# A change to a kernel

A Trainium2 kernel in raw Bass. Each change is traced through the code before it is run; then its result is given, and at the end why.

## The inputs

From the reference program:

~~~python
kernel_name = 'mk_prb_d2_jaxref_r8_f5b2c4'
~~~

The reference program's inputs, by name, type and shape:

~~~text
L0_attn_x: float32 [16, 256, 128]
L0_attn_Wq: float32 [128, 128]
L0_attn_Wk: float32 [128, 128]
L0_attn_Wv: float32 [128, 128]
L0_attn_Wo: float32 [128, 128]
L0_ffn_Wg: float32 [128, 8]
L0_ffn_bg: float32 [8]
L0_ffn_W1: float32 [8, 128, 512]
L0_ffn_b1: float32 [8, 512]
L0_ffn_W2: float32 [8, 512, 128]
L0_ffn_b2: float32 [8, 128]
L1_attn_w_qkv: float32 [128, 384]
L1_attn_w_proj: float32 [128, 128]
L1_attn_b_proj: float32 [128]
L1_ffn_W_r: float32 [128, 128]
L1_ffn_W_k: float32 [128, 128]
L1_ffn_W_v: float32 [128, 128]
L1_ffn_mu_r: float32 [128]
L1_ffn_mu_k: float32 [128]
~~~

## The kernel

This version passes the check below. Parts that the changes do not touch are left out, as marked.

~~~python
from contextlib import ExitStack
import numpy as np
import concourse.bass as bass
from concourse import mybir
P = 128
D = 128
H, DH = 16, 8
B, T = 16, 256
TOK = B * T
NT = TOK // P
GT = 4
NG = NT // GT
NE, HID, TOPK = 8, 512, 2
NC = HID // P
NS = TOK * TOPK // P + NE - 1
EPS_LN, EPS_DEN, EPS_GATE = 1e-5, 1e-6, 1e-8
BIG = 3.0e38
# ... lines 18 to 24 stand in the diff
    _at += _n
NCONST = _at
def constant_table():
    c = np.zeros((P, NCONST), np.float32)
    row, col = np.arange(P)[:, None], np.arange(P)[None, :]
    def put(name, a):
        lo, hi = CONSTS[name]
        c[:, lo:hi] = a
    put("ident", row == col)
# ... lines 34 to 40 stand in the diff
    ang = (np.arange(T, dtype=np.float32)[:, None] * inv[None, :].astype(np.float32)).astype(np.float32)
    cos, sin = np.cos(ang), np.sin(ang)
    cos = np.tile(np.concatenate([cos, cos], 1), (1, 2 * H))
    sin = np.tile(np.concatenate([sin, -sin], 1), (1, 2 * H))
    put("cos", cos.reshape(2, P, 2 * D).transpose(1, 0, 2).reshape(P, -1))
    put("sin", sin.reshape(2, P, 2 * D).transpose(1, 0, 2).reshape(P, -1))
    put("first", NE - np.arange(NE))
    put("tile_no", 1 + np.arange(NT))
    put("pair_no", 2 * row + np.arange(TOPK))
    put("slot_row", TOK * TOPK + 256 + row + P * np.arange(NS))
    return c
def build(nc, x_in, Wq, Wk, Wv, Wo, Wg, bg, W1, b1, W2, b2, w_qkv, w_proj, b_proj, W_r, W_k, W_v,
# ... lines 53 to 55 left out
    ds = bass.ds
    st = ExitStack()
    def sbuf(name, shape, dt=f32):
        return st.enter_context(nc.sbuf_tensor(name, shape, dt))
    def sem(name):
        return st.enter_context(nc.semaphore(name))
# ... lines 62 to 64 left out
    def const(name):
        lo, hi = CONSTS[name]
        return cst[:, lo:hi]
    ident = const("ident")
    x_sb = sbuf("x_sb", [P, NT, D])
    xn = [sbuf(f"xn{p}", [P, GT, D]) for p in range(2)]
# ... lines 71 to 76 left out
    wT = sbuf("wT", [P, 7, P])
    wg_sb = sbuf("wg_sb", [P, NE])
    wqkv2 = sbuf("wqkv2", [P, 3 * D])
    wproj = sbuf("wproj", [P, D])
    mu = sbuf("mu", [P, 2])
# ... lines 82 to 86 left out
    bias3 = sbuf("bias3", [3, NBIAS], bf16)
    ones_bf = sbuf("ones_bf", [P, P], bf16)
# ... lines 89 to 91 left out
    mv = [sbuf(f"mv{p}", [P, GT, 2]) for p in range(2)]
    ve = [sbuf(f"ve{p}", [P, GT]) for p in range(2)]
    rstd = [sbuf(f"rstd{p}", [P, GT]) for p in range(2)]
    mhalf = sbuf("mhalf", [P, GT])
    eps_ln = sbuf("eps_ln", [P, GT])
# ... lines 97 to 127 left out
    hid = [sbuf(f"hid{n}", [P, HID]) for n in range(2)]
    hidT = [sbuf(f"hidT{n}", [P, NC, P]) for n in range(2)]
    outer = [sbuf(f"outer{r}", [P, H * DH * DH])[:, :] for r in range(2)]
    cq = sbuf("cq", [P, H * DH * DH])[:, :]
    att = sbuf("att", [P, 5, D])
# ... lines 133 to 141 stand in the diff
    bias_in, bias_split, bias_rows = sem("bias_in"), sem("bias_split"), sem("bias_rows")
    small_ready, pool_const = sem("small_ready"), sem("pool_const")
    ln_stats, ln_mv, ve_ready, rstd_ready = sem("ln_stats"), sem("ln_mv"), sem("ve_ready"), sem("rstd_ready")
    xn_ready, xT_ps, xT_ready = sem("xn_ready"), sem("xT_ps"), sem("xT_ready")
    xn_saved = [sem("xn_saved0"), sem("xn_saved1")]
    lg_ps, lg_ready, qkv_ps, qkv_raw = sem("lg_ps"), sem("lg_ready"), sem("qkv_ps"), sem("qkv_raw")
    route, gate_in, gate_exp = sem("route"), sem("gate_in"), sem("gate_exp")
    rank_in, rank_ps = sem("rank_in"), sem("rank_ps")
    hot_half = sem("hot_half")
    hot_ready, tab_ps, exp_ready, idx_ready = sem("hot_ready"), sem("tab_ps"), sem("exp_ready"), sem("idx_ready")
    sine_ready, cosine_ready, rot_ready, phi_parts, phi_ready = (
        sem("sine_ready"), sem("cosine_ready"), sem("rot_ready"), sem("phi_parts"), sem("phi_ready"))
    xg_in = [sem(f"xg_in{n}") for n in range(NX)]
    xgT_ps, xgT_ready, up_ps, gelu_ready = sem("xgT_ps"), sem("xgT_ready"), sem("up_ps"), sem("gelu_ready")
    hT_ps, hT_ready, down_ps, ye_ready = sem("hT_ps"), sem("hT_ready"), sem("down_ps"), sem("ye_ready")
    ye_out = [sem(f"ye_out{n}") for n in range(NX)]
    outer_ready, cum_ps, cq_ready, num_ready, y_ready = (
        sem("outer_ready"), sem("cum_ps"), sem("cq_ready"), sem("num_ready"), sem("y_ready"))
    den_ready, rden_ready, yT_ps, yT_ready, o_ps, o_ready, x_attn = (
        sem("den_ready"), sem("rden_ready"), sem("yT_ps"), sem("yT_ready"), sem("o_ps"), sem("o_ready"), sem("x_attn"))
    ITS = NG // 2
    def after_first(it):
        return not (isinstance(it, int) and it == 0)
# ... lines 165 to 167 left out
    def stats1_vector(v, g, p):
        for k in range(GT):
            last = nc.vector.bn_stats(stats[p][:, k, :], x_sb[:, ds(g * GT + k, 1), :])
        last.then_inc(ln_stats, 1)
        wait_alone(v, ln_stats, g + 1)
        for k in range(GT):
            last = nc.vector.bn_aggr(mv[p][:, k, :], stats[p][:, k, :])
        last.then_inc(ln_mv, 1)
    def norm1_vector(v, g, p):
        v.wait_ge(rstd_ready, g + 1)
        if not (isinstance(g, int) and g < 2):
            v.wait_ge(xT_ps, g - 1)
            v.wait_ge(xn_saved[p], (g // 2) * 16)
        for k in range(GT):
            last = nc.vector.tensor_scalar(xn[p][:, k, :], x_sb[:, ds(g * GT + k, 1), :].rearrange("p a d -> p (a d)"),
                                           mv[p][:, k, 0:1], rstd[p][:, k:k + 1], ALU.subtract, ALU.mult)
        last.then_inc(xn_ready, 1)
    def rstd_pool(pool, g, p):
        pool.wait_ge(ln_mv, g + 1)
        nc.gpsimd.tensor_tensor(ve[p][:, :], mv[p][:, :, 1], eps_ln[:, :], ALU.add).then_inc(ve_ready, 1)
        pool.wait_ge(ve_ready, g + 1)
        nc.gpsimd.tensor_tensor(rstd[p][:, :], ve[p][:, :], mhalf[:, :], ALU.pow).then_inc(rstd_ready, 1)
    def xT_tensor(pe, g, p):
        pe.wait_ge(xn_ready, g + 1)
        if not (isinstance(g, int) and g < 2):
            pe.wait_ge(xT_ready, g - 1)
        for k in range(GT):
            last = nc.tensor.transpose(ps[p][:, k * P:(k + 1) * P], xn[p][:, k, :], ident)
        last.then_inc(xT_ps, 1)
    def project1_tensor(pe, g, p):
        pe.wait_ge(xT_ready, g + 1)
        if not (isinstance(g, int) and g < 2):
# ... lines 200 to 210 left out
    def xT_scalar(act, g, p):
# ... lines 212 to 214 left out
        nc.scalar.copy(xT[p][:, :, :].rearrange("p a b -> p (a b)"), ps[p]).then_inc(xT_ready, 1)
# ... lines 216 to 223 left out
    def ahead_by_one(eng, first, then, between=None):
# ... lines 225 to 248 left out
    def xg_transpose(pe, base, s, shared=None):
# ... lines 250 to 256 left out
        nc.tensor.transpose(ps[6][:, 0:P], xg[n][:, :], ident).then_inc(xgT_ps, 1)
# ... lines 258 to 286 left out
    def out_copy(act, base, s):
# ... lines 288 to 291 left out
        nc.scalar.copy(ye[n][:, :], ps[7][:, 0:D]).then_inc(ye_ready, 1)
    def xgT_copy(act, base, s):
# ... lines 294 to 297 left out
        nc.scalar.copy(xgT[p][:, :], ps[6][:, 0:P]).then_inc(xgT_ready, 1)
# ... lines 299 to 304 left out
    def hidT_copy(act, base, s):
# ... lines 306 to 309 left out
        nc.scalar.copy(hidT[p][:, :, :].rearrange("p a b -> p (a b)"), ps[5]).then_inc(hT_ready, 1)
    def expert_scalar(act, base, s, last=NS, between=None):
# ... lines 312 to 323 left out
    def sine(pool, b, p):
# ... lines 325 to 328 left out
        nc.gpsimd.tensor_tensor(rot_e[p][:, :].rearrange("p (t c) -> p t c", t=2), tiles_of(b),
                                const("sin").rearrange("p (t c) -> p t c", t=2), ALU.mult).then_inc(sine_ready, 1)
    def rotary(v, b, p):
        if not (isinstance(b, int) and b < 2):
            v.wait_ge(phi_ready, b - 1)
        nc.vector.tensor_tensor(rot[p][:, :].rearrange("p (t c) -> p t c", t=2), tiles_of(b),
                                const("cos").rearrange("p (t c) -> p t c", t=2), ALU.mult).then_inc(cosine_ready, 1)
# ... lines 336 to 342 left out
    def exp_relu(act, b, p):
        act.wait_ge(rot_ready, b + 1)
        nc.scalar.activation(rot_e[p][:, :], rot[p][:, :], ACT.Exp)
        nc.scalar.activation(rot[p][:, :], rot[p][:, :], ACT.Relu).then_inc(phi_parts, 1)
    def phi(v, b, p):
        v.wait_ge(phi_parts, b + 1)
        nc.vector.scalar_tensor_tensor(out=tiles_of(b), in0=rot_e[p][:, :].rearrange("p (t c) -> p t c", t=2), scalar=1.0,
                                       in1=rot[p][:, :].rearrange("p (t c) -> p t c", t=2),
                                       op0=ALU.min, op1=ALU.add).then_inc(phi_ready, 1)
    def attn_outer(v, b, r):
# ... lines 353 to 359 left out
        nc.vector.tensor_tensor(outer[r].rearrange("p (h d e) -> p h d e", d=DH, e=DH),
                                k.unsqueeze(3).broadcast_to([P, H, DH, DH]),
                                vv.unsqueeze(2).broadcast_to([P, H, DH, DH]), ALU.mult).then_inc(outer_ready, 1)
    def attn_cumsum(pe, b, r):
        i = b * 2 + r
        pe.wait_ge(outer_ready, i + 1)
        if not (isinstance(i, int) and i == 0):
            pe.wait_ge(cq_ready, i * 2)
        for half in range(2):
            cols = slice(half * 512, half * 512 + 512)
            nc.tensor.matmul(ps[half], const("tri_incl"), outer[r][:, cols], start=True, stop=(r == 0))
            if r:
                nc.tensor.matmul(ps[half], const("ones"), outer[0][:, cols], start=False, stop=True)
        last = nc.tensor.matmul(ps[2][:, 0:D], const("tri_incl"), qkv3[:, ds(i, 1), D:2 * D],
                                start=True, stop=(r == 0))
        if r:
            last = nc.tensor.matmul(ps[2][:, 0:D], const("ones"), qkv3[:, ds(i - 1, 1), D:2 * D],
                                    start=False, stop=True)
        last.then_inc(cum_ps, 1)
    def attn_apply(v, b, r):
        i = b * 2 + r
        q = qkv3[:, ds(i, 1), 0:D].rearrange("p a c -> p (a c)")
        v.wait_ge(cum_ps, i + 1)
        nc.vector.tensor_tensor(cqk, ps[2][:, 0:D], q, ALU.mult).then_inc(cq_ready, 1)
        for half in range(2):
            last = nc.vector.tensor_tensor(
                cq[:, half * 512:half * 512 + 512].rearrange("p (c e) -> p c e", e=DH),
                ps[half].rearrange("p (c e) -> p c e", e=DH),
                qkv3[:, ds(i, 1), half * 64:half * 64 + 64].rearrange("p a c -> p (a c)").unsqueeze(2).broadcast_to([P, 64, DH]),
                ALU.mult)
        last.then_inc(cq_ready, 1)
    def attn_divide(v, i):
        v.wait_ge(cq_ready, i * 2 + 1)
        nc.vector.tensor_reduce(den, cqk.rearrange("p (h d) -> p h d", d=DH), AX.X, ALU.add).then_inc(den_ready, 1)
# ... lines 394 to 396 left out
        nc.vector.reciprocal(rden, den).then_inc(rden_ready, 1)
        v.wait_ge(cq_ready, i * 2 + 2)
        nc.vector.tensor_reduce(num.rearrange("p (h e) -> p h e", e=DH),
                                cq.rearrange("p (h d e) -> p h e d", d=DH, e=DH), AX.X, ALU.add).then_inc(num_ready, 1)
        v.wait_ge(num_ready, i + 1)
        v.wait_ge(rden_ready, i + 1)
        if not (isinstance(i, int) and i == 0):
            v.wait_ge(yT_ps, i)
        nc.vector.tensor_tensor(y_tok.rearrange("p (h e) -> p h e", e=DH), num.rearrange("p (h e) -> p h e", e=DH),
                                rden.unsqueeze(2).broadcast_to([P, H, DH]), ALU.mult).then_inc(y_ready, 1)
    def attn_transpose(pe, i, j):
        pe.wait_ge(y_ready, i + 1)
        pe.wait_ge(xgT_ready, j)
        nc.tensor.transpose(ps[6][:, P:2 * P], y_tok, ident).then_inc(yT_ps, 1)
    def attn_project(pe, i, j):
        pe.wait_ge(yT_ready, i + 1)
        pe.wait_ge(ye_ready, j)
        nc.tensor.matmul(ps[7][:, 0:D], yT0, wT[:, 3, :], start=True, stop=True).then_inc(o_ps, 1)
    def attn_yT(act, i):
        act.wait_ge(yT_ps, i + 1)
        if not (isinstance(i, int) and i == 0):
            act.wait_ge(o_ps, i)
        nc.scalar.copy(yT0, ps[6][:, P:2 * P]).then_inc(yT_ready, 1)
    def attn_o(act, i):
        act.wait_ge(o_ps, i + 1)
        if not (isinstance(i, int) and i == 0):
            act.wait_ge(x_attn, i)
        nc.scalar.copy(o_tok, ps[7][:, 0:D]).then_inc(o_ready, 1)
    def attn_add(pool, i):
        pool.wait_ge(o_ready, i + 1)
        nc.gpsimd.tensor_tensor(x_sb[:, i, :], o_tok, x_sb[:, i, :], ALU.add).then_inc(x_attn, 1)
    at = [0]
    def view(n):
# ... lines 430 to 449 stand in the diff
        sem("x1_ready"), sem("ln2_stats"), sem("ln2_mv"), sem("ve2_ready"), sem("rstd2_ready"))
    x1_part = sem("x1_part")
    xn2_ready, xT2_ps, xT2_ready, mu_x, mixed = sem("xn2_ready"), sem("xT2_ps"), sem("xT2_ready"), sem("mu_x"), sem("mixed")
# ... lines 453 to 475 stand in the diff
                last = nc.vector.scalar_tensor_tensor(
                    out=xi, in0=ymoe[p][:, (n * TOPK + k) * D:(n * TOPK + k + 1) * D],
                    scalar=sel[k][:, ds(g * GT + n, 1)], in1=xi, op0=ALU.mult, op1=ALU.add)
            last.then_inc(x1_part if k == 0 else x1_ready, 1)
            wait_alone(v, x1_part if k == 0 else x1_ready, g + 1)
        for n in range(GT):
            last = nc.vector.bn_stats(stats[p][:, n, :], x_sb[:, ds(g * GT + n, 1), :])
        last.then_inc(ln2_stats, 1)
        wait_alone(v, ln2_stats, g + 1)
# ... lines 485 to 651 stand in the diff
    with nc.Block() as block:
        @block.sync
        def _(sp):
            for lo, n, s in ((0, 2 * GT, x_first), (2 * GT, NT - 2 * GT, x_rest)):
                sp.dma_start(x_sb[:, lo:lo + n, :],
                             x_in.rearrange("b t d -> (b t) d").rearrange("(n p) d -> p n d", p=P)[:, lo:lo + n, :]
                             ).then_inc(s, 16)
            def save(it):
                for p in range(2):
                    g = it * 2 + p
                    sp.wait_ge(xn_ready, g + 1)
                    sp.dma_start(xn_dram.rearrange("(n p) d -> p n d", p=P)[:, ds(g * GT, GT), :], xn[p][:, :, :]
                                 ).then_inc(xn_saved[p], 16)
            save(0)
            sp.dma_start(w1_sb[:, :, :], W1.rearrange("e f h -> f e h")).then_inc(late_in, 16)
            sp.dma_start(w2_sb[:, :, :], W2.rearrange("e (c p) f -> p (e c) f", p=P)).then_inc(late_in, 16)
            with sp.Fori(1, ITS) as it:
# ... lines 669 to 687 stand in the diff
            act.dma_start(cst[:, :], consts).then_inc(consts_in, 16)
            for n, w in enumerate((Wq, Wk, Wv, Wo, W_r, W_k, W_v)):
                act.dma_start(w_raw[:, n, :], w).then_inc(wts_in, 16)
            act.dma_start(wg_sb[:, :], Wg).then_inc(wts_in, 16)
            act.dma_start(bias_sp[:, 0:NE * HID // P], b1.rearrange("e h -> (e h)").rearrange("(p c) -> p c", p=P)).then_inc(bias_in, 16)
            act.dma_start(bias_sp[:, NE * HID // P:BIASP // P], b2.rearrange("e h -> (e h)").rearrange("(p c) -> p c", p=P)).then_inc(bias_in, 16)
            act.dma_start(bias_sp[:, BIASP // P:NBIAS // P], b_proj.rearrange("(p c) -> p c", p=P)).then_inc(bias_in, 16)
            act.dma_start(bg_sb[:, :], bg.rearrange("(a e) -> a e", a=1).broadcast_to([P, NE])).then_inc(bias_in, 16)
            act.dma_start(mu[:, 0:1], mu_r.rearrange("(p c) -> p c", p=P)).then_inc(bias_in, 16)
            act.dma_start(mu[:, 1:2], mu_k.rearrange("(p c) -> p c", p=P)).then_inc(bias_in, 16)
            act.dma_start(wqkv2[:, :], w_qkv).then_inc(late_in, 16)
# ... lines 699 to 705 stand in the diff
                for lo, hi in ((0, BIAS2), (BIAS2, BIASP), (BIASP, NBIAS)):
                    act.dma_start(bias3[n:n + 1, lo:hi].rearrange("a (p c) -> a p c", p=P),
                                  bias_part[:, n, lo // P:hi // P]).then_inc(bias_rows, 16)
            act.wait_ge(gate_in, 1)
            nc.scalar.activation(rt[3][:, :, :], rt[3][:, :, :], ACT.Exp).then_inc(gate_exp, 1)
# ... lines 711 to 713 left out
            def step(b, base, s, p):
                i = b * 2 + s // 2
                after = s % 2 == 1 and not (isinstance(i, int) and i == 0)
# ... lines 717 to 719 left out
                if s == 2 and not (isinstance(b, int) and b > B - 2):
# ... lines 721 to 724 left out
            with act.Fori(1, NFULL // 2 - 1) as bb:
# ... lines 726 to 730 left out
                    step(b, b * SPI, s, b % 2)
            j = NFULL * SPI
            expert_scalar(act, 0, j, between=lambda: attn_yT(act, NT - 1))
            attn_o(act, NT - 1)
# ... lines 735 to 748 stand in the diff
            nc.gpsimd.memset(eps_ln[:, :], EPS_LN).then_inc(pool_const, 1)
            pool.wait_ge(pool_const, 2)
            def rs(it):
                for p in range(2):
                    rstd_pool(pool, it * 2 + p, p)
            rs(0)
            with pool.Fori(1, ITS) as it:
# ... lines 756 to 760 left out
            for p in range(2):
                pool.wait_ge(xn_saved[p], 16 * ITS)
            for j in range(AHEAD):
                gather(pool, j)
            for j in range(NS):
                if j + AHEAD < NS:
                    gather(pool, j + AHEAD)
                scatter(pool, j)
                if j % SPI == SPI - 2 and j // SPI < NFULL:
                    if j // SPI + 2 < B:
# ... lines 771 to 781 stand in the diff
            pe.wait_ge(wts_in, 16 * 8)
            for n in range(7):
                last = nc.tensor.transpose(ps[4 + n // 4][:, (n % 4) * P:(n % 4 + 1) * P], w_raw[:, n, :], ident)
            last.then_inc(wT_ps, 1)
            pe.wait_ge(wT_ready, 2)
# ... lines 787 to 789 left out
            pe.wait_ge(lg_ready, NG)
            nc.tensor.matmul(ps[0][:, 0:NT * NE], tri_bf[:, :], m_bf[:, :, :].rearrange(flat), start=True, stop=False)
            nc.tensor.matmul(ps[0][:, 0:NT * NE], ones_bf[:, :], cex_bf[:, :, :].rearrange(flat), start=False, stop=True)
            nc.tensor.matmul(ps[1][:, 0:NE], ones_bf[:, :], cin_bf[:, :], start=True, stop=True).then_inc(rank_ps, 1)
# ... lines 794 to 803 left out
            with pe.Fori(1, ITS) as it:
# ... lines 805 to 811 left out
            def expert(reg, j):
                pe.reg_load(reg, slot_exp[0:1, ds(j, 1)])
# ... lines 814 to 825 left out
            def step(b, base, s):
                i = b * 2 + s // 2
                if s % 2 == 0:
                    o = i - 1 if not (isinstance(i, int) and i < 2) else None
                    expert_tensor(base, s, yT=o, o=o, between=lambda: attn_cumsum(pe, b, s // 2))
                elif isinstance(i, int) and i == 0:
# ... lines 832 to 839 left out
            with pe.Fori(1, NFULL) as b:
                for s in range(SPI):
                    step(b, b * SPI, s)
            j = NFULL * SPI
            expert_tensor(0, j, yT=NT - 1, o=NT - 1, between=lambda: attn_transpose(pe, NT - 1, j + 4))
            attn_project(pe, NT - 1, j + 1)
            expert_tensor(0, j + 1, yT=NT, o=NT)
# ... lines 847 to 860 stand in the diff
            v.wait_ge(consts_in, 16)
            nc.vector.tensor_copy(ones_bf[:, :], const("ones"))
            nc.vector.tensor_copy(tri_bf[:, :], const("tri_excl"))
            nc.vector.tensor_copy(iota_bf[:, :], const("iota")).then_inc(small_ready, 1)
# ... lines 865 to 867 left out
            TS(one_mu[:, :], mu[:, :], -1.0, 1.0, ALU.mult, ALU.add)
# ... lines 869 to 882 left out
            def per_tile(a):
                return a.unsqueeze(2).broadcast_to([P, NT, NE])
            def per_expert(a):
                return a.unsqueeze(1).broadcast_to([P, NT, NE])
            def row(n):
# ... lines 888 to 890 left out
            v.wait_ge(lg_ready, NG)
            done(TT(logits, lg[:, :, :], per_expert(bg_sb[:, :]), ALU.add))
            cur = logits
            for k in range(TOPK):
                done(RED(row(k), cur, AX.X, ALU.max))
                done(TT(A3[0], cur, per_tile(row(k)), ALU.is_equal))
                done(TT(A3[0], A3[0], per_expert(const("first")), ALU.mult))
                done(RED(row(2), A3[0], AX.X, ALU.max))
                done(TT(oh[k][:, :, :], per_expert(const("first")), per_tile(row(2)), ALU.is_equal))
                if k == 0:
                    TT(A3[3], logits, per_tile(row(0)), ALU.subtract).then_inc(gate_in, 1)
                    done(nc.vector.scalar_tensor_tensor(out=A3[1], in0=oh[0][:, :, :], scalar=-BIG, in1=logits,
                                                        op0=ALU.mult, op1=ALU.add))
                    cur = A3[1]
            done(TT(A3[0], oh[0][:, :, :], oh[1][:, :, :], ALU.add))
            nc.vector.tensor_copy(m_bf[:, :, :], A3[0])
            a, b_, sh = 0, 1, 1
            while sh < NT:
                nc.vector.tensor_copy(rt[b_][:, 0:sh, :], rt[a][:, 0:sh, :])
                done(TT(rt[b_][:, sh:, :], rt[a][:, sh:, :], rt[a][:, 0:NT - sh, :], ALU.add))
# ... lines 911 to 914 left out
            done(TS(e8[:, 0, :], ps[1][:, 0:NE], float(P - 1), None, ALU.add))
# ... lines 916 to 919 left out
            for sh in (1, 2, 4):
                nc.vector.tensor_copy(e8[:, b2_, 0:sh], e8[:, a_, 0:sh])
                done(TT(e8[:, b2_, sh:], e8[:, a_, sh:], e8[:, a_, 0:NE - sh], ALU.add))
# ... lines 923 to 936 left out
            def onehots(it):
                for p in range(2):
# ... lines 939 to 949 left out
                    for k in range(TOPK):
                        TT(hot_val[p][:, 0, k, :, :], hot_hi[p][:, k, :, :],
                           const("tile_no")[:, ds(g * GT, GT)].unsqueeze(2).broadcast_to([P, GT, NS]), ALU.mult)
                        last = TS(hot_val[p][:, 1, k, :, :], hot_hi[p][:, k, :, :], const("pair_no")[:, k:k + 1], None, ALU.mult)
                    last.then_inc(hot_ready, 1)
            onehots(0)
            with v.Fori(1, ITS) as it:
                onehots(it)
            done(TT(cmp8[:, :, :], const("iota")[:, 0:NS].unsqueeze(2).broadcast_to([P, NS, NE]),
                    ends.unsqueeze(1).broadcast_to([P, NS, NE]), ALU.is_ge))
            done(RED(tab[:, 0, :], cmp8[:, :, :], AX.X, ALU.add))
            done(TS(tab[:, 0, :], tab[:, 0, :], float(NE - 1), None, ALU.min))
            nc.vector.tensor_copy(slot_exp[:, :], tab[:, 0, :]).then_inc(exp_ready, 1)
            v.wait_ge(tab_ps, NG)
            done(TS(tab[:, 1, :], ps[2][:, 0:NS], float(2 * P), -float(2 * P), ALU.mult, ALU.add))
            TS(tab[:, 3, :], ps[2][:, 0:NS], 0.0, None, ALU.is_equal)
            done(TT(tab[:, 2, :], ps[2][:, NS:2 * NS], tab[:, 1, :], ALU.add))
            done(TT(tab[:, 3, :], tab[:, 3, :], const("slot_row"), ALU.mult))
            done(TT(tab[:, 3, :], tab[:, 3, :], tab[:, 2, :], ALU.add))
# ... lines 969 to 973 left out
            RED(row(5), A3[3], AX.X, ALU.add)
            TT(A3[1], A3[3], oh[0][:, :, :], ALU.mult)
            done(TT(A3[2], A3[3], oh[1][:, :, :], ALU.mult))
            RED(row(6), A3[1], AX.X, ALU.add)
            RED(row(7), A3[2], AX.X, ALU.add)
            done(nc.vector.reciprocal(row(8), row(5)))
            TT(row(6), row(6), row(8), ALU.mult)
            done(TT(row(7), row(7), row(8), ALU.mult))
            done(nc.vector.scalar_tensor_tensor(out=row(9), in0=row(6), scalar=EPS_GATE, in1=row(7), op0=ALU.add, op1=ALU.add))
            done(nc.vector.reciprocal(row(10), row(9)))
            TT(sel[0][:, :], row(6), row(10), ALU.mult)
            done(TT(sel[1][:, :], row(7), row(10), ALU.mult))
# ... lines 986 to 1005 left out
            with v.Fori(1, B // 2 - 1) as bb:
                for p in range(2):
                    batch(bb * 2 + p, p, 2)
            batch(B - 2, 0, 1)
            batch(B - 1, 1, 0)
# ... lines 1011 to 1031 stand in the diff
        'L1_ffn_W_k', 'L1_ffn_W_v', 'L1_ffn_mu_r', 'L1_ffn_mu_k']
def kernel(**inputs):
    import concourse.bacc as _bacc
    from concourse.bass_utils import run_bass_kernel_spmd as _run
    nc = _bacc.Bacc("TRN2", target_bir_lowering=False, num_devices=1)
    arrays, args = {}, []
    for name in _INS:
        a = np.ascontiguousarray(inputs[name])
# ... lines 1040 to 1043 left out
    out = nc.dram_tensor("out_0", (B, T, D), mybir.dt.float32, kind="ExternalOutput").ap()
# ... lines 1045 to 1047 left out
~~~

## The check

Each version is built for the chip and then run in the instruction-level simulator with its race detector on. The run must end, and the outputs must be finite and agree with the reference within bounds. A version can fail by a data race, a semaphore race, a deadlock, NaN or inf, wrong values, a read of memory that it has not written, or a refusal by the build. The simulator fills memory that was never written with NaN and refuses most reads of bytes that still belong to an earlier tile.

## Change 1, to the kernel above

~~~diff
--- before.py
+++ after.py
@@ -18,7 +18,7 @@
 BIAS2, BIASP, NBIAS = NE * HID, NE * HID + NE * D, NE * HID + NE * D + D
 CONSTS = {}
 _at = 0
-for _name, _n in (("ident", P), ("tri_incl", P), ("tri_excl", P), ("ones", P), ("head_block", P),
+for _name, _n in (("ident", P), ("tri_incl", P), ("tri_excl", P), ("ones", P), ("head_mask", P + H),
                   ("iota", P), ("cos", 2 * 2 * P), ("sin", 2 * 2 * P), ("first", NE), ("tile_no", NT),
                   ("pair_no", TOPK), ("slot_row", NS)):
     CONSTS[_name] = (_at, _at + _n)
@@ -34,7 +34,7 @@
     put("tri_incl", row <= col)
     put("tri_excl", row < col)
     put("ones", 1.0)
-    put("head_block", row // DH == col // DH)
+    put("head_mask", np.concatenate([row // DH == col // DH, row // DH == np.arange(H)[None, :]], 1))
     put("iota", col + 0 * row)
     half = DH // 2
     inv = np.float32(10000.0) ** (-np.arange(half, dtype=np.float32) / np.float32(half))
@@ -133,9 +133,8 @@
     cqk, num, y_tok, yT0, o_tok = (att[:, n, :] for n in range(5))
     dens = sbuf("dens", [P, 2, H])
     den, rden = dens[:, 0, :], dens[:, 1, :]
-    ps = [st.enter_context(nc.psum_tensor(f"bank{n}", [P, 512], f32)) for n in range(8)]
-    for n in range(8):
-        ps[n] = ps[n][:, :]
+    ps_all = st.enter_context(nc.psum_tensor("banks", [P, 8 * 512], f32))
+    ps = [ps_all[:, n * 512:(n + 1) * 512] for n in range(8)]
     consts_in, wts_in, late_in = sem("consts_in"), sem("wts_in"), sem("late_in")
     x_first, x_rest = sem("x_first"), sem("x_rest")
     wT_ps, wT_ready = sem("wT_ps"), sem("wT_ready")
@@ -430,20 +429,23 @@
         at[0] += n
         return qkv[:, at[0] - n:at[0]]
     GP = GT * P
+    DA = D + H
     ymoe = [view(GT * TOPK * D) for _ in range(2)]
     xT2 = [view(2 * (T + 1)) for _ in range(2)]
     mix_t = [[view(GP) for _ in range(2)] for _ in range(2)]
     e_q, r_q, phi_q = view(GP), view(GP), view(GP)
     e_k, r_k, phi_k = view(GP), view(GP), view(GP)
-    v_aug = view(GT * (D + 1))
-    kvm = view(2 * D)
-    skm = view(2 * D)
-    rcp = view(GP)
+    v_aug = view(GT * DA).rearrange("p (n c) -> p n c", c=DA)
+    kvm = view(2 * DA).rearrange("p (b c) -> p b c", c=DA)
+    rcp = view(GT * H).rearrange("p (n h) -> p n h", h=H)
+    y1 = view(GP)
     yT1 = view(GP)
-    e_r, sig = view(GP), view(GP)
-    k_act = view(GP)
+    tanh_r = view(GP)
+    k_relu, k_act = view(GP), view(GP)
     res = [outer[p][:, 0:GP] for p in range(2)]
     assert at[0] <= NT * 3 * D
+    kv_bank = ps_all[:, 2 * 512:4 * 512].rearrange("p (n c) -> p n c", c=2 * D)
+    nd_bank = ps_all[:, 6 * 512:8 * 512].rearrange("p (n c) -> p n c", c=256)
     g_exp = sem("g_exp")
     y_in = [sem("y_in0"), sem("y_in1")]
     x1_ready, ln2_stats, ln2_mv, ve2_ready, rstd2_ready = (
@@ -453,23 +455,27 @@
     q_ps, kv_ps, r_ps, kf_ps = sem("q_ps"), sem("kv_ps"), sem("r_ps"), sem("kf_ps")
     qparts, kparts, v_ready = sem("qparts"), sem("kparts"), sem("v_ready")
     phiq_ready, phik_ready, kact_ready = sem("phiq_ready"), sem("phik_ready"), sem("kact_ready")
-    KV_ps, KV_ready, nd_ps, rcp_ready, yT1_ready = sem("KV_ps"), sem("KV_ready"), sem("nd_ps"), sem("rcp_ready"), sem("yT1_ready")
-    er_ready, sig_parts, vf_ps, pr_ps = sem("er_ready"), sem("sig_parts"), sem("vf_ps"), sem("pr_ps")
-    out_parts, res_ready = sem("out_parts"), sem("res_ready")
+    relu_ready = sem("relu_ready")
+    KV_ps, KV_ready, nd_ps, rcp_ready, y1_ready = sem("KV_ps"), sem("KV_ready"), sem("nd_ps"), sem("rcp_ready"), sem("y1_ready")
+    yT1_ps, yT1_ready = sem("yT1_ps"), sem("yT1_ready")
+    tanh_ready, vf_ps, pr_ps = sem("tanh_ready"), sem("vf_ps"), sem("pr_ps")
+    ffn_ready, rest_ready, res_ready = sem("ffn_ready"), sem("rest_ready"), sem("res_ready")
     out_done = [sem("out_done0"), sem("out_done1")]
     pads = sem("pads")
-    def late(g):
-        return not isinstance(g, int)
-    def load_y(sp, it, p):
-        g = it * 2 + p
-        if late(it):
+    def from_(g, n):
+        return not isinstance(g, int) or g >= n
+    def till(g, n):
+        return not isinstance(g, int) or g <= n
+    def x1_of(g):
+        return x_sb[:, ds(g * GT, GT), :].rearrange("p a c -> p (a c)")
+    def load_y(sp, g, p):
+        if from_(g, 2):
             sp.wait_ge(x1_ready, g - 1)
         sp.dma_start(ymoe[p].rearrange("p (n c) -> p n c", n=GT),
                      y_dram[0:TOK * TOPK, :].rearrange("(n p k) d -> p n (k d)", p=P, k=TOPK)[:, ds(g * GT, GT), :]
                      ).then_inc(y_in[p], 16)
-    def front_vector(v, it, p):
-        g = it * 2 + p
-        v.wait_ge(y_in[p], (it + 1) * 16)
+    def combine(v, g, p):
+        v.wait_ge(y_in[p], (g // 2 + 1) * 16)
         for k in range(TOPK):
             for n in range(GT):
                 xi = x_sb[:, ds(g * GT + n, 1), :].rearrange("p a c -> p (a c)")
@@ -485,167 +491,234 @@
         for n in range(GT):
             last = nc.vector.bn_aggr(mv[p][:, n, :], stats[p][:, n, :])
         last.then_inc(ln2_mv, 1)
-    def norm2_vector(v, it, p):
-        g = it * 2 + p
+    def rstd2(pool, g, p):
+        pool.wait_ge(ln2_mv, g + 1)
+        nc.gpsimd.tensor_tensor(ve[p][:, :], mv[p][:, :, 1], eps_ln[:, :], ALU.add).then_inc(ve2_ready, 1)
+        pool.wait_ge(ve2_ready, g + 1)
+        nc.gpsimd.tensor_tensor(rstd[p][:, :], ve[p][:, :], mhalf[:, :], ALU.pow).then_inc(rstd2_ready, 1)
+    def norm2(v, g, p):
         v.wait_ge(rstd2_ready, g + 1)
-        if late(it):
+        if from_(g, 2):
             v.wait_ge(xT2_ps, g - 1)
         for n in range(GT):
             last = nc.vector.tensor_scalar(xn[p][:, n, :], x_sb[:, ds(g * GT + n, 1), :].rearrange("p a c -> p (a c)"),
                                            mv[p][:, n, 0:1], rstd[p][:, n:n + 1], ALU.subtract, ALU.mult)
         last.then_inc(xn2_ready, 1)
+    def xT2_transpose(pe, g, p):
+        pe.wait_ge(xn2_ready, g + 1)
+        if from_(g, 2):
+            pe.wait_ge(yT1_ready, g - 1)
+        elif g == 1:
+            pe.wait_ge(xT2_ready, 1)
+        for n in range(GT):
+            last = nc.tensor.transpose(ps[1][:, n * P:(n + 1) * P], xn[p][:, n, :], ident)
+        last.then_inc(xT2_ps, 1)
     def xT2_of(p):
         return xT2[p].rearrange("p (b t) -> p b t", t=T + 1)
-    def mix_vector(v, it, p):
-        g = it * 2 + p
+    def xT2_copy(act, g, p):
+        act.wait_ge(xT2_ps, g + 1)
+        if from_(g, 2):
+            act.wait_ge(q_ps, g - 1)
+            act.wait_ge(mixed, g - 1)
+        nc.scalar.copy(xT2_of(p)[:, :, 1:T + 1], ps[1].rearrange("p (b t) -> p b t", t=T)).then_inc(xT2_ready, 1)
+        act.wait_ge(xT2_ready, g + 1)
+        if from_(g, 2):
+            act.wait_ge(kf_ps, g - 1)
+        for m in range(2):
+            last = nc.scalar.activation(mix_t[p][m].rearrange("p (b t) -> p b t", t=T), xT2_of(p)[:, :, 1:T + 1],
+                                        ACT.Copy, scale=mu[:, m:m + 1])
+        last.then_inc(mu_x, 1)
+    def mix(v, g, p):
         v.wait_ge(mu_x, g + 1)
         for m in range(2):
             t = mix_t[p][m].rearrange("p (b t) -> p b t", t=T)
             last = nc.vector.scalar_tensor_tensor(out=t, in0=xT2_of(p)[:, :, 0:T], scalar=one_mu[:, m:m + 1],
                                                   in1=t, op0=ALU.mult, op1=ALU.add)
         last.then_inc(mixed, 1)
-    def back_vector(v, it, p):
-        g = it * 2 + p
+    def phi_k_vector(v, g):
         v.wait_ge(kparts, g + 1)
+        if from_(g, 1):
+            v.wait_ge(KV_ps, g)
         nc.vector.scalar_tensor_tensor(out=phi_k, in0=e_k, scalar=1.0, in1=r_k, op0=ALU.min, op1=ALU.add
                                        ).then_inc(phik_ready, 1)
+    def phi_q_vector(v, g):
         v.wait_ge(qparts, g + 1)
+        if from_(g, 1):
+            v.wait_ge(nd_ps, g)
         nc.vector.scalar_tensor_tensor(out=phi_q, in0=e_q, scalar=1.0, in1=r_q, op0=ALU.min, op1=ALU.add
                                        ).then_inc(phiq_ready, 1)
-        v.wait_ge(kf_ps, g + 1)
-        nc.vector.tensor_scalar(k_act, ps[5], 0.0, None, ALU.max).then_inc(kact_ready, 1)
-        v.wait_ge(kact_ready, g * 2 + 1)
-        nc.vector.tensor_tensor(k_act, k_act, k_act, ALU.mult).then_inc(kact_ready, 1)
-        v.wait_ge(er_ready, g + 1)
-        nc.vector.tensor_scalar(sig, e_r, 1.0, None, ALU.add).then_inc(sig_parts, 1)
+    def square_keys(v, g):
+        v.wait_ge(relu_ready, g + 1)
+        if from_(g, 1):
+            v.wait_ge(vf_ps, g)
+        nc.vector.tensor_tensor(k_act, k_relu, k_relu, ALU.mult).then_inc(kact_ready, 1)
+    def mask_KV(v, g):
         v.wait_ge(KV_ps, g + 1)
-        for b in range(2):
-            nc.vector.tensor_tensor(kvm[:, b * D:(b + 1) * D], ps[0][:, b * 256:b * 256 + D], const("head_block"), ALU.mult)
-            last = nc.vector.tensor_scalar(skm[:, b * D:(b + 1) * D], const("head_block"), ps[0][:, b * 256 + D:b * 256 + D + 1],
-                                           None, ALU.mult)
-        last.then_inc(KV_ready, 1)
-        v.wait_ge(sig_parts, g * 2 + 1)
-        nc.vector.reciprocal(sig, sig).then_inc(sig_parts, 1)
+        if from_(g, 1):
+            v.wait_ge(nd_ps, g)
+        nc.vector.tensor_tensor(kvm, ps[0].rearrange("p (b c) -> p b c", b=2)[:, :, 0:DA],
+                                const("head_mask").unsqueeze(1).broadcast_to([P, 2, DA]), ALU.mult
+                                ).then_inc(KV_ready, 1)
+    def divide(v, g):
         v.wait_ge(nd_ps, g + 1)
-        nc.vector.reciprocal(rcp, ps[6]).then_inc(rcp_ready, 1)
+        nc.vector.reciprocal(rcp, nd_bank[:, :, D:DA]).then_inc(rcp_ready, 1)
         v.wait_ge(rcp_ready, g + 1)
-        nc.vector.tensor_tensor(yT1, ps[1], rcp, ALU.mult).then_inc(yT1_ready, 1)
+        if from_(g, 1):
+            v.wait_ge(yT1_ps, g)
+        nc.vector.tensor_tensor(y1.rearrange("p (n h d) -> p n h d", h=H, d=DH),
+                                nd_bank[:, :, 0:D].rearrange("p n (h d) -> p n h d", d=DH),
+                                rcp.unsqueeze(3).broadcast_to([P, GT, H, DH]), ALU.mult).then_inc(y1_ready, 1)
+    def ffn(v, g, p):
         v.wait_ge(vf_ps, g + 1)
-        v.wait_ge(sig_parts, g * 2 + 2)
-        if late(it):
-            v.wait_ge(out_done[p], it * 16)
-        nc.vector.tensor_tensor(res[p], ps[2], sig, ALU.mult).then_inc(out_parts, 1)
-        v.wait_ge(out_parts, g * 2 + 1)
-        nc.vector.tensor_tensor(res[p], res[p], x_sb[:, ds(g * GT, GT), :].rearrange("p a c -> p (a c)"),
-                                ALU.add).then_inc(out_parts, 1)
-        v.wait_ge(out_parts, g * 2 + 2)
+        v.wait_ge(tanh_ready, g + 1)
+        if from_(g, 2):
+            v.wait_ge(out_done[p], g // 2 * 16)
+        nc.vector.scalar_tensor_tensor(out=res[p], in0=tanh_r, scalar=1.0, in1=ps[5], op0=ALU.add, op1=ALU.mult
+                                       ).then_inc(ffn_ready, 1)
+    def add_x1(pool, g, p):
+        pool.wait_ge(ffn_ready, g + 1)
+        nc.gpsimd.tensor_tensor(res[p], res[p], x1_of(g), ALU.add).then_inc(rest_ready, 1)
+    def finish(v, g, p):
+        v.wait_ge(rest_ready, g + 1)
         v.wait_ge(pr_ps, g + 1)
-        nc.vector.tensor_tensor(res[p], ps[3], res[p], ALU.add).then_inc(res_ready, 1)
-    def front_scalar(act, it, p):
-        g = it * 2 + p
-        act.wait_ge(xT2_ps, g + 1)
-        if late(it):
-            act.wait_ge(kv_ps, g - 1)
-            act.wait_ge(mixed, g - 1)
-        nc.scalar.copy(xT2_of(p)[:, :, 1:T + 1], ps[7].rearrange("p (b t) -> p b t", t=T)).then_inc(xT2_ready, 1)
-        act.wait_ge(xT2_ready, g + 1)
-        if late(it):
-            act.wait_ge(kf_ps, g - 1)
-        for m in range(2):
-            last = nc.scalar.activation(mix_t[p][m].rearrange("p (b t) -> p b t", t=T), xT2_of(p)[:, :, 1:T + 1],
-                                        ACT.Copy, scale=mu[:, m:m + 1])
-        last.then_inc(mu_x, 1)
-    def back_scalar(act, it, p):
-        g = it * 2 + p
-        notfirst = late(it) or p
+        nc.vector.tensor_tensor(res[p], ps[6], res[p], ALU.add).then_inc(res_ready, 1)
+    def k_scalar(act, g):
         act.wait_ge(kv_ps, g + 1)
-        if notfirst:
+        if from_(g, 1):
             act.wait_ge(phik_ready, g)
             act.wait_ge(KV_ps, g)
-        for hf in range(2):
-            kk = ps[2 + hf].rearrange("p (n c) -> p n c", c=2 * D)
-            nc.scalar.activation(e_k[:, hf * 256:hf * 256 + 256].rearrange("p (n c) -> p n c", c=D), kk[:, :, 0:D], ACT.Exp)
-            last = nc.scalar.activation(r_k[:, hf * 256:hf * 256 + 256].rearrange("p (n c) -> p n c", c=D), kk[:, :, 0:D], ACT.Relu)
-        last.then_inc(kparts, 1)
-        for hf in range(2):
-            kk = ps[2 + hf].rearrange("p (n c) -> p n c", c=2 * D)
-            last = nc.scalar.copy(v_aug.rearrange("p (n c) -> p n c", c=D + 1)[:, hf * 2:hf * 2 + 2, 0:D], kk[:, :, D:2 * D])
-        last.then_inc(v_ready, 1)
+        nc.scalar.activation(e_k.rearrange("p (n c) -> p n c", c=D), kv_bank[:, :, 0:D], ACT.Exp)
+        nc.scalar.activation(r_k.rearrange("p (n c) -> p n c", c=D), kv_bank[:, :, 0:D], ACT.Relu).then_inc(kparts, 1)
+        nc.scalar.copy(v_aug[:, :, 0:D], kv_bank[:, :, D:2 * D]).then_inc(v_ready, 1)
+    def q_scalar(act, g):
         act.wait_ge(q_ps, g + 1)
-        if notfirst:
+        if from_(g, 1):
             act.wait_ge(phiq_ready, g)
-        nc.scalar.activation(e_q, ps[1], ACT.Exp)
-        nc.scalar.activation(r_q, ps[1], ACT.Relu).then_inc(qparts, 1)
+        nc.scalar.activation(e_q, ps[7], ACT.Exp)
+        nc.scalar.activation(r_q, ps[7], ACT.Relu).then_inc(qparts, 1)
+    def yT1_copy(act, g):
+        act.wait_ge(yT1_ps, g + 1)
+        if from_(g, 1):
+            act.wait_ge(pr_ps, g)
+        nc.scalar.copy(yT1, ps[1]).then_inc(yT1_ready, 1)
+    def keys_scalar(act, g):
+        act.wait_ge(kf_ps, g + 1)
+        if from_(g, 1):
+            act.wait_ge(kact_ready, g)
+        nc.scalar.activation(k_relu, ps[5], ACT.Relu).then_inc(relu_ready, 1)
+    def gate_scalar(act, g):
         act.wait_ge(r_ps, g + 1)
-        if notfirst:
-            act.wait_ge(sig_parts, g * 2 - 1)
-        nc.scalar.activation(e_r, ps[4], ACT.Exp, scale=-1.0).then_inc(er_ready, 1)
-    def front_tensor(pe, it, p):
-        g = it * 2 + p
-        pe.wait_ge(xn2_ready, g + 1)
-        if late(it) or p:
-            pe.wait_ge(xT2_ready, g)
+        if from_(g, 1):
+            act.wait_ge(ffn_ready, g)
+        nc.scalar.activation(tanh_r, ps[4], ACT.Tanh, scale=0.5).then_inc(tanh_ready, 1)
+    def qkv_tensor(pe, g, p):
+        pe.wait_ge(xT2_ready, g + 1)
+        if from_(g, 1):
+            pe.wait_ge(v_ready, g)
         for n in range(GT):
-            last = nc.tensor.transpose(ps[7][:, n * P:(n + 1) * P], xn[p][:, n, :], ident)
-        last.then_inc(xT2_ps, 1)
-    def back_tensor(pe, it, p):
-        g = it * 2 + p
-        notfirst = late(it) or p
-        pe.wait_ge(xT2_ready, g + 1)
-        if notfirst:
-            pe.wait_ge(res_ready, g)
-        for n in range(GT):
-            last = nc.tensor.matmul(ps[2 + n // 2][:, (n % 2) * 256:(n % 2) * 256 + 256],
-                                    xT2_of(p)[:, n // 2, 1 + (n % 2) * P:1 + (n % 2) * P + P],
+            last = nc.tensor.matmul(kv_bank[:, n, :], xT2_of(p)[:, n // 2, 1 + (n % 2) * P:1 + (n % 2) * P + P],
                                     wqkv2[:, D:3 * D], start=True, stop=True)
         last.then_inc(kv_ps, 1)
-        if notfirst:
-            pe.wait_ge(yT1_ready, g)
-        nc.tensor.matmul(ps[1], wqkv2[:, 0:D], xT2_of(p)[:, :, 1:T + 1], start=True, stop=True).then_inc(q_ps, 1)
+        if from_(g, 1):
+            pe.wait_ge(y1_ready, g)
+        nc.tensor.matmul(ps[7], wqkv2[:, 0:D], xT2_of(p)[:, :, 1:T + 1], start=True, stop=True).then_inc(q_ps, 1)
+    def y1_transpose(pe, g):
+        pe.wait_ge(y1_ready, g + 1)
+        for n in range(GT):
+            last = nc.tensor.transpose(ps[1][:, n * P:(n + 1) * P], y1[:, n * P:(n + 1) * P], ident)
+        last.then_inc(yT1_ps, 1)
+    def rk_tensor(pe, g, p):
         pe.wait_ge(mixed, g + 1)
-        if notfirst:
-            pe.wait_ge(er_ready, g)
+        if from_(g, 1):
+            pe.wait_ge(tanh_ready, g)
         for n in range(GT):
             last = nc.tensor.matmul(ps[4][:, n * P:(n + 1) * P], mix_t[p][0][:, n * P:(n + 1) * P], wT[:, 4, :],
                                     start=True, stop=True)
         last.then_inc(r_ps, 1)
-        if notfirst:
-            pe.wait_ge(kact_ready, g * 2 - 1)
+        if from_(g, 1):
+            pe.wait_ge(ffn_ready, g)
         nc.tensor.matmul(ps[5], wT[:, 5, :], mix_t[p][1], start=True, stop=True).then_inc(kf_ps, 1)
+    def project2_tensor(pe, g):
+        pe.wait_ge(yT1_ready, g + 1)
+        for n in range(GT):
+            o = ps[6][:, n * P:(n + 1) * P]
+            nc.tensor.matmul(o, yT1[:, n * P:(n + 1) * P], wproj[:, :], start=True, stop=False)
+            last = nc.tensor.matmul(o, ones_bf[0:3, :], bias3[:, BIASP:BIASP + D], start=False, stop=True)
+        last.then_inc(pr_ps, 1)
+    def KV_tensor(pe, g):
         pe.wait_ge(phik_ready, g + 1)
         pe.wait_ge(v_ready, g + 1)
-        if notfirst:
+        if from_(g, 1):
             pe.wait_ge(KV_ready, g)
         for b in range(2):
             for r in range(2):
                 n = 2 * b + r
-                last = nc.tensor.matmul(ps[0][:, b * 256:b * 256 + D + 1], phi_k[:, n * D:(n + 1) * D],
-                                        v_aug[:, n * (D + 1):(n + 1) * (D + 1)], start=(r == 0), stop=(r == 1))
+                last = nc.tensor.matmul(ps[0][:, b * 256:b * 256 + DA], phi_k[:, n * D:(n + 1) * D],
+                                        v_aug[:, n, :], start=(r == 0), stop=(r == 1))
         last.then_inc(KV_ps, 1)
-        pe.wait_ge(kact_ready, g * 2 + 2)
+    def values_tensor(pe, g):
+        pe.wait_ge(kact_ready, g + 1)
         for n in range(GT):
-            last = nc.tensor.matmul(ps[2][:, n * P:(n + 1) * P], k_act[:, n * P:(n + 1) * P], wT[:, 6, :],
+            last = nc.tensor.matmul(ps[5][:, n * P:(n + 1) * P], k_act[:, n * P:(n + 1) * P], wT[:, 6, :],
                                     start=True, stop=True)
         last.then_inc(vf_ps, 1)
+    def nd_tensor(pe, g):
         pe.wait_ge(KV_ready, g + 1)
         pe.wait_ge(phiq_ready, g + 1)
-        for b in range(2):
-            cols = slice(b * T, b * T + T)
-            nc.tensor.matmul(ps[1][:, cols], kvm[:, b * D:(b + 1) * D], phi_q[:, cols], start=True, stop=True)
-            last = nc.tensor.matmul(ps[6][:, cols], skm[:, b * D:(b + 1) * D], phi_q[:, cols], start=True, stop=True)
+        if from_(g, 1):
+            pe.wait_ge(res_ready, g)
+        for n in range(GT):
+            last = nc.tensor.matmul(nd_bank[:, n, 0:DA], phi_q[:, n * P:(n + 1) * P], kvm[:, n // 2, :],
+                                    start=True, stop=True)
         last.then_inc(nd_ps, 1)
-        pe.wait_ge(yT1_ready, g + 1)
-        for n in range(GT):
-            o = ps[3][:, n * P:(n + 1) * P]
-            nc.tensor.matmul(o, yT1[:, n * P:(n + 1) * P], wproj[:, :], start=True, stop=False)
-            last = nc.tensor.matmul(o, ones_bf[0:3, :], bias3[:, BIASP:BIASP + D], start=False, stop=True)
-        last.then_inc(pr_ps, 1)
-    def rstd2(pool, it, p):
-        g = it * 2 + p
-        pool.wait_ge(ln2_mv, g + 1)
-        nc.gpsimd.tensor_tensor(ve[p][:, :], mv[p][:, :, 1], eps_ln[:, :], ALU.add).then_inc(ve2_ready, 1)
-        pool.wait_ge(ve2_ready, g + 1)
-        nc.gpsimd.tensor_tensor(rstd[p][:, :], ve[p][:, :], mhalf[:, :], ALU.pow).then_inc(rstd2_ready, 1)
+    def group_tensor(pe, g, p):
+        qkv_tensor(pe, g, p)
+        if from_(g, 1):
+            y1_transpose(pe, g - 1)
+        rk_tensor(pe, g, p)
+        if till(g, NG - 2):
+            xT2_transpose(pe, g + 1, 1 - p)
+        if from_(g, 1):
+            project2_tensor(pe, g - 1)
+        KV_tensor(pe, g)
+        values_tensor(pe, g)
+        nd_tensor(pe, g)
+    def group_vector(v, g, p):
+        if till(g, NG - 2):
+            norm2(v, g + 1, 1 - p)
+        if till(g, NG - 3):
+            combine(v, g + 2, p)
+        phi_k_vector(v, g)
+        square_keys(v, g)
+        phi_q_vector(v, g)
+        if from_(g, 1):
+            finish(v, g - 1, 1 - p)
+        mask_KV(v, g)
+        if till(g, NG - 2):
+            mix(v, g + 1, 1 - p)
+        ffn(v, g, p)
+        divide(v, g)
+    def group_scalar(act, g, p):
+        k_scalar(act, g)
+        if from_(g, 1):
+            yT1_copy(act, g - 1)
+        q_scalar(act, g)
+        keys_scalar(act, g)
+        gate_scalar(act, g)
+        if till(g, NG - 2):
+            xT2_copy(act, g + 1, 1 - p)
+    def group_pool(pool, g, p):
+        if till(g, NG - 3):
+            rstd2(pool, g + 2, p)
+        add_x1(pool, g, p)
+    def groups(eng, group):
+        for g in range(2):
+            group(eng, g, g)
+        with eng.Fori(1, ITS - 1) as it:
+            for p in range(2):
+                group(eng, it * 2 + p, p)
+        for g in range(NG - 2, NG):
+            group(eng, g, g % 2)
     NFULL = NT // 2
     SPI = 4
     TAIL = NS - NFULL * SPI
@@ -669,19 +742,20 @@
                 save(it)
             for n in range(NX):
                 sp.wait_ge(ye_out[n], 16 * len(range(n, NS, NX)))
-            load_y(sp, 0, 0)
-            load_y(sp, 0, 1)
-            def save_out(it, p):
-                g = it * 2 + p
+            for g in range(3):
+                load_y(sp, g, g % 2)
+            def save_out(g, p):
                 sp.wait_ge(res_ready, g + 1)
                 sp.dma_start(out.rearrange("b t d -> (b t) d").rearrange("(n p) d -> p n d", p=P)[:, ds(g * GT, GT), :],
                              res[p].rearrange("p (n d) -> p n d", n=GT)).then_inc(out_done[p], 16)
-            with sp.Fori(1, ITS) as it:
+            with sp.Fori(0, ITS - 2) as it:
                 for p in range(2):
-                    load_y(sp, it, p)
-                    save_out(it - 1, p)
+                    load_y(sp, it * 2 + (3 + p), 1 - p)
+                    save_out(it * 2 + p, p)
+            load_y(sp, NG - 1, 1)
+            for g in range(NG - 4, NG):
+                save_out(g, g % 2)
             for p in range(2):
-                save_out(ITS - 1, p)
                 sp.wait_ge(out_done[p], 16 * ITS)
         @block.scalar
         def _(act):
@@ -699,7 +773,8 @@
             act.dma_start(wproj[:, :], w_proj).then_inc(late_in, 16)
             act.wait_ge(wT_ps, 1)
             nc.scalar.copy(wT[:, 0:4, :].rearrange("p a b -> p (a b)"), ps[4]).then_inc(wT_ready, 1)
-            nc.scalar.copy(wT[:, 4:7, :].rearrange("p a b -> p (a b)"), ps[5][:, 0:3 * P]).then_inc(wT_ready, 1)
+            nc.scalar.copy(wT[:, 4:6, :].rearrange("p a b -> p (a b)"), ps[5][:, 0:2 * P])
+            nc.scalar.activation(wT[:, 6, :], ps[5][:, 2 * P:3 * P], ACT.Copy, scale=0.5).then_inc(wT_ready, 1)
             ahead_by_one(act, xT_scalar, project1_scalar)
             act.wait_ge(bias_split, 5)
             for n in range(3):
@@ -735,14 +810,9 @@
             for j in range(j + 1, NS):
                 expert_scalar(act, 0, j)
             act.wait_ge(pads, 3)
-            front_scalar(act, 0, 0)
-            front_scalar(act, 0, 1)
-            back_scalar(act, 0, 0)
-            back_scalar(act, 0, 1)
-            with act.Fori(1, ITS) as it:
-                for p in range(2):
-                    front_scalar(act, it, p)
-                    back_scalar(act, it, p)
+            xT2_copy(act, 0, 0)
+            groups(act, group_scalar)
+            yT1_copy(act, NG - 1)
         @block.gpsimd
         def _(pool):
             nc.gpsimd.memset(mhalf[:, :], -0.5).then_inc(pool_const, 1)
@@ -771,11 +841,9 @@
                         sine(pool, j // SPI + 2, j // SPI % 2)
                 if j % 2 and j // 2 - 1 in range(NT):
                     attn_add(pool, j // 2 - 1)
-            for p in range(2):
-                rstd2(pool, 0, p)
-            with pool.Fori(1, ITS) as it:
-                for p in range(2):
-                    rstd2(pool, it, p)
+            for g in range(2):
+                rstd2(pool, g, g)
+            groups(pool, group_pool)
         @block.tensor
         def _(pe):
             pe.wait_ge(consts_in, 16)
@@ -847,14 +915,10 @@
             for j in range(j + 2, NS):
                 expert_tensor(0, j)
             pe.wait_ge(pads, 3)
-            front_tensor(pe, 0, 0)
-            front_tensor(pe, 0, 1)
-            back_tensor(pe, 0, 0)
-            back_tensor(pe, 0, 1)
-            with pe.Fori(1, ITS) as it:
-                for p in range(2):
-                    front_tensor(pe, it, p)
-                    back_tensor(pe, it, p)
+            xT2_transpose(pe, 0, 0)
+            groups(pe, group_tensor)
+            y1_transpose(pe, NG - 1)
+            project2_tensor(pe, NG - 1)
         @block.vector
         def _(v):
             TT, TS, RED = nc.vector.tensor_tensor, nc.vector.tensor_scalar, nc.vector.tensor_reduce
@@ -1011,21 +1075,13 @@
             v.wait_ge(x_attn, NT)
             for p in range(2):
                 nc.vector.memset(xT2_of(p)[:, :, 0:1], 0.0).then_inc(pads, 1)
-            nc.vector.memset(v_aug.rearrange("p (n c) -> p n c", c=D + 1)[:, :, D:D + 1], 1.0).then_inc(pads, 1)
-            for p in range(2):
-                front_vector(v, 0, p)
-            for p in range(2):
-                norm2_vector(v, 0, p)
-            for p in range(2):
-                mix_vector(v, 0, p)
-            for p in range(2):
-                back_vector(v, 0, p)
-            with v.Fori(1, ITS) as it:
-                for p in range(2):
-                    front_vector(v, it, p)
-                    norm2_vector(v, it, p)
-                    mix_vector(v, it, p)
-                    back_vector(v, it, p)
+            nc.vector.memset(v_aug[:, :, D:DA], 1.0).then_inc(pads, 1)
+            combine(v, 0, 0)
+            norm2(v, 0, 0)
+            combine(v, 1, 1)
+            mix(v, 0, 0)
+            groups(v, group_vector)
+            finish(v, NG - 1, 1)
     return st
 _INS = ['L0_attn_x', 'L0_attn_Wq', 'L0_attn_Wk', 'L0_attn_Wv', 'L0_attn_Wo', 'L0_ffn_Wg', 'L0_ffn_bg', 'L0_ffn_W1',
         'L0_ffn_b1', 'L0_ffn_W2', 'L0_ffn_b2', 'L1_attn_w_qkv', 'L1_attn_w_proj', 'L1_attn_b_proj', 'L1_ffn_W_r',
~~~

### Trace

1. Hunks, in the diff's order.
   - Constants: `head_block` (128 columns) becomes `head_mask` (144), so `cst` grows by 64 B per partition.
   - PSUM: eight bank tensors become `ps_all` with `ps[n]` as slices.
   - Views in `qkv`: `v_aug`, `kvm`, `rcp`, `y1`, `tanh_r`, `k_relu`, plus `kv_bank` (banks 2-3) and `nd_bank` (6-7).
   - Semaphores: `relu_ready`, `y1_ready`, `yT1_ps`, `tanh_ready`, `ffn_ready`, `rest_ready` come in; `er_ready`, `sig_parts`, `out_parts` go.
   - Front/back functions become small steps, pipelined by `group_*` and `groups`.
   - Sync: new order of `load_y` and `save_out`.
   - Scalar: `wT[:, 6, :]` scaled by 0.5.
   - Pool, tensor and vector tails call `groups`; the memset of `v_aug` covers 16 columns.

2. Sizes. NT = 32, NG = 8, ITS = 4. View columns: 2048 + 1028 + 2048 + 3072 + 576 + 288 + 64 + 512 + 512 + 512 + 1024 = 11684, against `NT * 3 * D` = 12288. The assert holds. `ps_all` is 16 KiB per partition, exactly PSUM, and each `ps[n]` is one 2 KiB bank.

3. Does `groups` visit each group once? Python gives 0 and 1, `Fori(1, ITS - 1)` gives it = 1, 2, so 2..5, then 6 and 7. In the loop `till` returns True; the largest g is 5, so `combine(v, g + 2, p)` reaches 7 and `rstd2` reaches 7. At 6, `norm2`, `mix`, `xT2_transpose` and `xT2_copy` reach 7. Complete.

4. Arithmetic of attention. KV puts `phi_k.T @ v_aug` in `ps[0][:, b*256 : +144]`: 128 value columns and 16 copies of the key sum. `head_mask` keeps (row//8 == col//8) and (row//8 == h). `nd_tensor` uses `phi_q` (dims by tokens) as stationary, giving tokens by 144: numerators, then one denominator per head. `divide` broadcasts `rcp` over DH. `y1` is token-major, `y1_transpose` gives dims by tokens, and `project2_tensor` uses it as lhsT. It agrees with the old formula.

5. Arithmetic of the feed-forward. sigmoid(r) = 0.5(1 + tanh(r/2)). `gate_scalar` uses `scale=0.5`, `ffn` forms (tanh + 1) * `ps[5]`, and weight 6 of `(Wq, Wk, Wv, Wo, W_r, W_k, W_v)` is W_v, halved once. `wT_ready` still reaches 2. The uncounted copy of 4:6 precedes the counted activation on ScalarE, whose queue the Trainium skill's PSUM page calls strict FIFO; the printed `exp_relu` relies on the same form, a counted second activation.

6. Accumulation bits. The Trainium skill's PSUM page says a first matmul clears bits over the whole bank. In `ps[0]`, b = 0 finishes both r before b = 1 starts. In `ps[6]` each pair `start=True`/`start=False` is adjacent. The nd outputs are single matmuls of 576 B at 1 KiB steps, none crossing a bank. No open sum is cleared.

7. Operands. Pool's `add_x1` touches only SBUF. VectorE instructions take one PSUM tensor each: `ffn` has `ps[5]`, `mask_KV` has `ps[0]`, `y1` has `nd_bank`. The y1 multiply has three free dims, like `attn_outer`. `kv_bank` and `nd_bank` reads span two banks; the Trainium skill's advanced page says one instruction may read multiple PSUM banks.

8. Bank 1 is shared by xT2 and y1 transposes. Order on PE: xT2(0), xT2(1), y1(0), xT2(2), y1(1)... xT2(1) waits `xT2_ready` 1. Does y1(0) overwrite xT2(1) before it is copied? `qkv_tensor(1)` before it waits `pe.wait_ge(xT2_ready, g + 1)` = 2. xT2(2) waits `yT1_ready` 1. After group 7, y1(7) follows `project2_tensor(6)`, which waited `yT1_ready` 7. Every reuse has a wait.

9. Banks 6 and 7. q(g) in 7 waits `y1_ready` g, when nd(g-1) has been read. Projection(g-1) in 6 waits `yT1_ready` g, which follows that read. nd(g) waits `res_ready` g, so `finish(g-1)` has read bank 6, and `phiq_ready` g+1, so ScalarE has read q from 7. Ordered.

10. Banks 0, 2-5. kv waits `v_ready` g, incremented after all three ScalarE reads. KV waits `KV_ready` g. r waits `tanh_ready` g. kf waits `ffn_ready` g; values wait `kact_ready` g+1, which follows ScalarE's read through `relu_ready`. No two engines share a bank unordered.

11. SBUF reuse, mid loop g = 3. `phi_k` waits `KV_ps` 3, `phi_q` and `kvm` wait `nd_ps` 3, `k_act` waits `vf_ps` 3, `y1` waits `yT1_ps` 3, `k_relu` waits `kact_ready` 3, `tanh_r` waits `ffn_ready` 3, and `yT1` for copy 2 waits `pr_ps` 2. `v_aug` waits `KV_ps` 3. `xT2_copy(4)` waits `q_ps` 3 and `mixed` 3, covering group 2; its `mix_t` writes wait `kf_ps` 3. Each names the last reader.

12. LayerNorm buffers. `combine(g+2, p)` overwrites `mv[p]` after `norm2(g, p)` on VectorE, and Pool's read of the older `mv` precedes `rstd2_ready`. `rstd2(g+2)` waits `ln2_mv` g+3, after norm2(g) read `rstd[p]`. xn waits `xT2_ps` g-1.

13. Result buffers. `ffn(g)` waits `out_done[p]` at g//2*16: group 2 needs 16, group 6 needs 48. `add_x1` waits `ffn_ready`, `finish` waits `rest_ready` and `pr_ps`, the save waits `res_ready`. Two saves on one `out_done[p]` cannot overlap, since `ffn(g+2)` needed the first.

14. Deadlock through sync? Loads 0, 1, 2; then load 3, save 0, load 4, save 1, load 5, save 2, load 6, save 3, load 7, saves 4..7. Load 4 sits behind save 0, which needs `finish(0)` in vector group 1; `combine(4)` is in group 2. Load 7 is behind save 3, needing `finish(3)` in group 4; `combine(7)` is in group 5. Parities `1 - p` match 3, 4, 5, 6. `ymoe` reuse waits `x1_ready` g-1. No cycle.

15. Deadlock in group 0 and 1. mix(0) needs `mu_x` 1 from ScalarE's prologue, which needs xT2(0) and norm2(0). PE's xT2(1) needs norm2(1), first in vector group 0. KV(0) follows; mask, `mix(1)` (ScalarE `xT2_copy(1)` at the end of group 0), ffn and divide proceed. In group 1, xT2(2) needs `yT1_copy(0)`, placed after `k_scalar(1)`, and norm2(2), whose `rstd2(2)` precedes `add_x1(0)` on Pool. `finish(0)` needs project2(0), ahead of KV(1) on PE. Pool's `rstd2(3)` needs `combine(3)`, before `finish(0)`. All meet.

16. Entry from layer 0. `pads` reaches 3 only after `x_attn` NT on VectorE; PE and ScalarE wait for it. The first bank-1 write follows VectorE's last printed attention read. Banks 7 and 2-3 are written only after `xT2_ready` 1, after ScalarE's expert copies. Ones in `v_aug[:, :, D:DA]` are covered by `pads`. Lines of the experts are partly left out.

17. Forecast: no fault was found. The riskiest access is the y1 transpose into bank 1 between two xT2 uses; `pe.wait_ge(xT2_ready, g + 1)` and `pe.wait_ge(yT1_ready, g - 1)` close it. What remains is unseen builder limits and left-out helpers such as `wait_alone`.

Verdict before the run: it passes the check (chance of passing: 88 in 100).

### Result

The version passed the check.

## Why change 1 passed

A near version deadlocked:

~~~text
DeadlockException: Deadlock detected!
simulate(): machine quiescent with 30 timeline(s) still parked — deadlock:
  The program has branches, so an instruction said to be still to come may never run.
  Core 0: PE is stuck at I-3572 (Matmult, kernel.py:645): yT1_ready (Sem199) is 7 and must be >= 8. Everything found on this core that adds to it has run; ACT I-1009 (TensorCopy,
~~~

From that version to this one:

~~~diff
--- before.py
+++ after.py
@@ -813,4 +813,5 @@
             xT2_copy(act, 0, 0)
             groups(act, group_scalar)
+            yT1_copy(act, NG - 1)
         @block.gpsimd
         def _(pool):
~~~

The near version breaks at the end of the skewed pipeline. `group_scalar` calls `yT1_copy(act, g - 1)` only under `from_(g, 1)`. Over groups 0 to 7 it therefore makes copies for groups 0 to 6, which is seven increments of `yT1_ready`. PE's epilogue runs `y1_transpose(pe, NG - 1)` and then `project2_tensor(pe, NG - 1)`, which starts with `pe.wait_ge(yT1_ready, g + 1)`. With g = 7 that wait needs 8. The ScalarE epilogue line `yT1_copy(act, NG - 1)` supplies the eighth increment and writes the `yT1` that the matmul reads. Its own waits can be met: `yT1_ps` 8 comes from PE's last transpose, and `pr_ps` 7 from the projection of group 6.

The near version lacks exactly that line. Its message shows PE stuck on a Matmult with `yT1_ready` at 7 and needing 8, and says that everything found that adds to it has run. From the code, `finish(v, NG - 1, 1)` would then wait for `pr_ps` 8, and the last save for `res_ready` 8; these are likely among the parked timelines, which the printed message does not name.

The deciding rule comes from the code and the message: a step delayed by one group needs one extra call after the last group on every engine that takes part.

On a chip. No chip run of this version is shown, and a pass in the simulator leaves that open.

The trace in hindsight. The forecast was right. Steps 8 to 13 close the bank and buffer reuse that the pass depends on. The place where the near version broke was not checked, though: step 1 omits the ScalarE tail, step 3 counts group visits but not the delayed calls, and step 15 tests deadlock in groups 0 and 1 only. Step 8 reaches y1(7) but does not follow it to the copy and the eighth `yT1_ready`. Step 16 leans on partly left-out expert lines, and step 17 names `wait_alone` as unseen; the result settles both doubts for the simulator only.

To carry over. When a change delays some steps by one group in a software pipeline, count the increments and waits of each delayed step through the epilogue of every engine, as well as the first groups.
